# A change to a kernel

A Trainium2 kernel in raw Bass. Each change is traced through the code before it is run; then its result is given, and at the end why.

## The inputs

From the reference program:

~~~python
kernel_name = 'mk_recurrent_d1_jaxref_r8_2b962f'
~~~

The reference program's inputs, by name, type and shape:

~~~text
L0_attn_x: float32 [16, 256, 128]
L0_attn_wq: float32 [32, 4, 4]
L0_attn_wk: float32 [32, 4, 4]
L0_attn_wv: float32 [32, 4, 4]
L0_attn_wi: float32 [4, 384]
L0_attn_bi: float32 [4]
L0_attn_wf: float32 [4, 384]
L0_attn_bf: float32 [4]
L0_attn_ln_w: float32 [128]
L0_ffn_router_w: float32 [128, 8]
L0_ffn_router_b: float32 [8]
L0_ffn_w1: float32 [8, 128, 1024]
L0_ffn_b1: float32 [8, 1024]
L0_ffn_w2: float32 [8, 512, 128]
L0_ffn_b2: float32 [8, 128]
~~~

## The kernel

This version passes the check below. Parts that the changes do not touch are left out, as marked.

~~~python
import itertools
from contextlib import ExitStack
import concourse.bass as bass
from concourse import mybir
F32 = mybir.dt.float32
F32R = mybir.dt.float32r
BF16 = mybir.dt.bfloat16
I32 = mybir.dt.int32
ALU = mybir.AluOpType
ACT = mybir.ActivationFunctionType
AX = mybir.AxisListType
P = 128
def mlstm_moe_block(nc, x, wq, wk, wv, wi, bi, wf, bf, ln_w, router_w, router_b, w1, b1, w2, b2, out):
    B, S, D = x.shape
    NTOK = B * S
    T = NTOK // P
    NH = bi.shape[0]
    DH = D // NH
    DA = DH + 1
    E = w1.shape[0]
    H2 = w1.shape[2]
    HID = H2 // 2
    HC = HID // P
    R = B * NH
    NBLK = T + E - 1
    NX = 4
    CH = 3
    assert NBLK % CH == 0 and S == 2 * P and D == P and R == 64
    NCH = NBLK // CH
    XG = 8
    TG = T // XG
    NV = (T + 2) // 3
    DVE_VL = (3, 5, 7, 8, 10)
    GS = 8
    FORGET = 3
    PICK_BANK = (2, 3, 3, 4)
    PICK_COL = (0, 0, S, 0)
    NBS = B // 4
    RIGHTS = {0: ((1, 2), (1, 3))}
    RIGHTS.update({b: ((2 + (b - 1) // 4, (b - 1) % 4),) for b in range(1, 4 * (NBS - 2) + 1)})
    NEG = -1.0e30
    GROUPS = [(0, 4), (4, 4), (8, 4), (12, 4)]
    NPC = 8
    TP = T // NPC
    NSTEPS = 35
    SMALL = 27
    SQUARES_AT = {1: (0,), 2: (1,), 3: (2, 3), 4: (4,), 5: (5,), 6: (6, 7)}
    STEPS_AT = {2: 1, 3: 1, 4: 2, 5: 1, 6: 2, 7: 1, 8: 5, 9: 5, 10: 5, 11: 4, 12: 2, 13: 2, 14: 2, 15: 2}
    GAMMA_AT = {11: 0, 12: 1, 14: 2, 15: 3}
    LATE = 9
    JL = NBLK - LATE
    CL = JL // CH
    SOLO = 8
    PRODUCTS_AT = {33: (0, 1), 34: (2, 3), 35: (4, 5), 36: (6, 7)}
    ADDS_AT = {37: (5, 6, 7)}
    POOL_ADDS = (0, 1, 2, 3, 4)
    JOINS_AT = {37: (0,), 38: (1, 2), 39: (3, 4), 40: (5, 6, 7, 8)}
    TOKENS_AT = {CH * c + 1: (c,) for c in range(6)}
    TOKENS_AT.update({17: (6, 7), 18: (8,), 20: (9,), 22: (10,), 25: (11,), 28: (12,)})
    GATHERS_AT = {18 + i: (i,) for i in range(LATE)}
    ROWS_AT = {8: (0,), 9: (1, 2, 3)}
    assert JL % CH == 0
    SCAT_AT = [0, 0] + [b for b in range(2, 14) for _ in range(2 if b in (2, 3, 4, 5, 7, 9) else 3)]
    assert len(SCAT_AT) == T
    GT = 8
    EPS_LN = 1e-5
    EPS_N = 1e-8
    NL = E + 2 * NH
    VL = D + NL
    BIG = 3.0e38
    xs_dram = nc.dram_tensor("xs_sorted", (NBLK * P, D), F32).ap()
    y_dram = nc.dram_tensor("y_tokens", (NTOK, D), F32).ap()
    sx_dram = nc.dram_tensor("s_and_x", (NTOK, 2 * D), F32).ap()
    sx_t = sx_dram.rearrange("(b p k) c -> b p k c", p=P, k=2)
    out_rows = out.rearrange("b s d -> (b s) d")
    nrow_dram = nc.dram_tensor("negated_rows", (E, H2), F32).ap()
# ... lines 77 to 81 left out
    with ctx:
        def sb(name, shape, dt=F32):
            return ctx.enter_context(nc.sbuf_tensor(name, shape, dt))
        def sem(name):
            return ctx.enter_context(nc.semaphore(name))
        x_sb = sb("x_sb", [P, T, D])
        xn = sb("xn", [P, T, D])
        xnT = sb("xnT", [P, NTOK])
        u_all = sb("u_all", [P, T, NH, DA])
        w1_sb = sb("w1_sb", [P, E, H2])
        yg = xnT[:, :].rearrange("p (t d) -> p t d", d=D)
        u_flat = u_all[:, :, :, :].rearrange("p t h c -> p (t h c)")
        gx = u_flat[:, 0:LATE * 2 * D].rearrange("p (i c) -> p i c", c=2 * D)
        wc = sb("wc", [P, 3, H2])
        xsT = sb("xsT", [P, 2, D])
        w2_sb = sb("w2_sb", [P, E * HC * D])
        xs_sb = sb("xs_sb", [P, NX, CH, D])
        ident = sb("ident", [P, P])
        ident_bf = sb("ident_bf", [P, P], BF16)
        tril = sb("tril", [P, P], BF16)
        ones_bf = sb("ones_bf", [P, P], BF16)
        zeros = sb("zeros", [P, S])
        block4 = sb("block4", [P, P])
        center = sb("center", [P, NH, DH])
        triones = sb("triones", [P, S])
        maskn = sb("maskn", [P, NH, P], BF16)
# ... lines 108 to 112 left out
        rb_sb = sb("rb_sb", [P, NL])
        gamma = sb("gamma", [P, D])
        b2_sb = sb("b2_sb", [P, E, D])
        stats = sb("stats", [P, T, 6])
        mv = sb("mv", [P, T, 2])
        NR = 64
# ... lines 119 to 145 left out
        past_i = sb("past_i", [P, NBLK], I32)
        idx = sb("idx", [P, NBLK], I32)
        left = sb("left", [P, 4, S], BF16)
        sel = sb("sel", [P, NBS, S], BF16)
        lmask = sb("lmask", [P, 2, 4])
        rmask = sb("rmask", [P, 2, NH])
        right = sb("right", [P, NH, NBS, S], BF16)
        tm = sb("tm", [P, 2, R])
        dm = sb("dm", [P, 2, NH, 3, P])
# ... lines 155 to 157 left out
        spare = sb("spare", [P, 4])
        q_all = x_sb[:, :, :].rearrange("p t d -> p (t d)")
        dflat = dm[:, :, :, :, :].rearrange("p i h m s -> p (i h m s)")
        cflat = cm[:, :, :, :, :].rearrange("p i h m s -> p (i h m s)")
        lgt = cflat[:, 0:T * NL].rearrange("p (t c) -> p t c", c=NL)
        gtok = cflat[:, 512:1152].rearrange("p (n k r) -> p n k r", n=5, r=R)
        f_tok, i_tok, f_abs, f_exp, f_one = [gtok[:, n, :, :] for n in range(5)]
        mm, nrest = [cflat[R:P, 1152 + n * S:1152 + (n + 1) * S] for n in range(2)]
        parts = cflat[:, 2176:2560].bitcast(BF16).rearrange("p (n s) -> p n s", n=3)
        gs, ns = parts[0:R, :, :], parts[R:P, :, :]
        grest = dflat[0:R, 1024:1024 + S]
        fdiff = ffn[R:P, 8 * D:8 * D + S]
        pick = dflat[:, 1536:2304].bitcast(BF16).rearrange("p (j n m) -> p j n m", j=NBS, n=3)
        sq = xn[:, :, :].rearrange("p t (h d) -> p t h d", h=NH)
        ssum, den, rden, coef, nveps, na, nb_, ny, ny2 = [cflat[:, n * T * NH:(n + 1) * T * NH] for n in range(9)]
        lz = cflat[:, 9 * T * NH:9 * T * NH + LATE * D].rearrange("p (i d) -> p i d", d=D)
        ys_sb = ffn[:, 0:2 * CH * D].rearrange("p (i n d) -> p i n d", i=2, n=CH)
        yb = ffn[:, 6 * D:8 * D].rearrange("p (i d) -> p i d", i=2)
        sy = ffn[:, 8 * D:10 * D].rearrange("p (i d) -> p i d", i=2)
        sg = dflat[:, 0:2 * HID].rearrange("p (i c t) -> p i c t", i=2, c=HC)
        uT = dflat[:, 2 * HID:4 * HID].rearrange("p (i c t) -> p i c t", i=2, c=HC)
        last_rows = wc[0:E, 0, :]
        natbd = dflat[:, 0:3 * P].rearrange("p (n m) -> p n m", n=3)
        gates_raw = dflat[0:2 * NH, 3 * P:3 * P + 3 * D]
        head_bank = ctx.enter_context(nc.psum_tensor("head_bank", [P, NH, 512], F32))
        bank = [ctx.enter_context(nc.psum_tensor(f"bank{i}", [P, 512], F32)) for i in (0, 1, 6, 7)]
        bank[2:2] = [head_bank[:, h, :] for h in range(NH)]
        xT_bank = [bank[i] for i in (0, 1, 6, 7)]
        def rows_bank(j):
            return bank[4][:, 0:P] if j >= 2 else bank[7][:, (2 + j) * P:(3 + j) * P]
        s_x = [sem(f"s_x{i}") for i in range(XG)]
        s_small = sem("s_small")
# ... lines 190 to 231 left out
        s_yst = [sem(f"s_yst{i}") for i in range(NX)]
        s_yg = [sem(f"s_yg{i}") for i in range(NPC)]
        s_norm = sem("s_norm")
        s_sy = sem("s_sy")
        s_id = sem("s_id")
        s_fina = sem("s_fina")
        s_sum = sem("s_sum")
        s_sq = sem("s_sq")
        s_prod = sem("s_prod")
        s_out = sem("s_out")
        s_wsmall = sem("s_wsmall")
# ... lines 243 to 282 left out
        s_ut = sem("s_ut")
        s_ute = sem("s_ute")
        s_ind = sem("s_ind")
        s_tri = sem("s_tri")
        s_cnt0 = sem("s_cnt0")
        s_maskc = sem("s_maskc")
        s_lc = sem("s_lc")
        s_uones = sem("s_uones")
        s_xone = sem("s_xone")
        s_xr = sem("s_xr")
        s_gamma = sem("s_gamma")
        s_yz = sem("s_yz")
        s_gm = sem("s_gm")
        s_sx = sem("s_sx")
        s_gx = [sem(f"s_gx{i}") for i in range(LATE)]
        s_late = sem("s_late")
        s_finv = sem("s_finv")
        s_finp = sem("s_finp")
        s_fin = sem("s_fin")
        NSMALL = 7
        block = ctx.enter_context(nc.Block())
        @block.sync
        def _(sp):
            def pairs_of(rows, g):
                return rows[:, g * TP:(g + 1) * TP, :].rearrange("p (b k) d -> p b (k d)", k=2)
            for i in range(XG):
                sp.dma_start(x_sb[:, i * TG:(i + 1) * TG, :], x_t[:, i * TG:(i + 1) * TG, :]).then_inc(s_x[i], 16)
            sp.dma_start(last_rows, w1[:, D - 1, :]).then_inc(s_lr, 16)
            for e in range(E):
                sp.dma_start(w1_sb[:, e, :], w1[e]).then_inc(s_w1, 16)
# ... lines 313 to 318 left out
            sp.dma_start(rows_of_p[:, 0:whole * E * D].rearrange("p (n c) -> p n c", n=whole),
                         blank.unsqueeze(1).to_broadcast([P, whole, E * D])).then_inc(s_fill, 16)
            sp.dma_start(rows_of_p[:, whole * E * D:NBLK * D], blank[:, 0:NBLK * D - whole * E * D]).then_inc(s_fill, 16)
            sp.wait_ge(s_w1, 16 * E)
            sp.dma_start(w1_sb[P - 1:P, :, :], b1.unsqueeze(0)).then_inc(s_b1, 16)
            sp.wait_ge(s_sc, 6)
            sp.dma_start(w2_sb[:, :].rearrange("p (e c d) -> p e c d", e=E, c=HC),
                         w2.rearrange("e (c p) d -> p e c d", p=P)).then_inc(s_w2, 16)
            sp.wait_ge(s_fill, 32)
            sp.dma_start(b2_sb[:, :, :], b2.partition_broadcast(P)).then_inc(s_w2, 16)
            sp.wait_ge(s_zero, 1)
            sp.wait_ge(s_sc, 9)
            sp.dma_start(y_dram.rearrange("(p n) d -> p (n d)", p=P).rearrange("p (m c) -> p m c", c=S),
                         zeros[:, :].unsqueeze(1).to_broadcast([P, T * D // S, S])).then_inc(s_yz, 16)
            def s_rows(g):
                sp.wait_ge(s_gm, g + 1)
                b0, nb = GROUPS[g]
                for b in range(b0, b0 + nb):
                    sp.dma_start(sx_t[b][:, :, 0:D], xn[:, 2 * b:2 * b + 2, :]).then_inc(s_sx, 16)
            sp.wait_ge(s_scat, 16 * T)
            for c in range(NCH):
                if c >= NX:
                    sp.wait_ge(s_xsp, (c - NX + 1) * CH)
                    sp.wait_ge(s_idx, c - NX + 1)
                sp.dma_start(xs_sb[:, c % NX, :, :],
                             xs_dram[c * CH * P:(c + 1) * CH * P, :].rearrange("(n p) d -> p n d", p=P)).then_inc(s_xs[c % NX], 16)
                if c == NX + 1:
                    sp.wait_ge(s_sc, B)
                    for g in range(NPC):
                        sp.dma_start(pairs_of(x_sb, g), x_pairs[:, g * TP // 2:(g + 1) * TP // 2, :]).then_inc(s_xr, 16)
                if c == NX + 3:
                    sp.wait_ge(s_xr, 16 * NPC)
                    for b in range(B):
                        sp.dma_start(sx_t[b][:, :, D:2 * D], x_sb[:, 2 * b:2 * b + 2, :]).then_inc(s_sx, 16)
                for g in ROWS_AT.get(c, ()):
                    s_rows(g)
            for i in range(NX):
                sp.wait_ge(s_yst[i], 16 * CH * len(range(i, CL, NX)))
            for g in range(NPC):
                sp.dma_start(pairs_of(yg, g), y_t[:, g * TP // 2:(g + 1) * TP // 2, :]).then_inc(s_yg[g], 16)
            for g in range(NPC):
                if g in POOL_ADDS:
                    sp.wait_ge(s_finp, POOL_ADDS.index(g) + 1)
                else:
                    sp.wait_ge(s_finv, g + 1 - len([i for i in POOL_ADDS if i < g]))
                sp.dma_start(out_t[:, g * TP // 2:(g + 1) * TP // 2, :], pairs_of(yg, g)).then_inc(s_out, 16)
            sp.wait_ge(s_out, 16 * NPC)
            sp.wait_ge(s_fin, 16 * LATE)
        @block.gpsimd
        def _(pool):
            pool.memset(zeros[:, :], 0.0).then_inc(s_zero, 1)
            pool.memset(ident[:, :], 0.0).then_inc(s_const, 1)
            pool.memset(block4[:, :], 1.0).then_inc(s_const, 1)
            pool.memset(center[:, :, :], -1.0 / DH).then_inc(s_const, 1)
            pool.wait_ge(s_const, 3)
            pool.affine_select(out=ident[:, :], in_=ident[:, :], compare_op=ALU.not_equal, fill=1.0,
                               base=0, pattern=[[-1, P]], channel_multiplier=1).then_inc(s_const, 1)
# ... lines 376 to 378 left out
            pool.affine_select(out=center[:, :, :], in_=center[:, :, :], compare_op=ALU.is_ge, fill=0.0,
                               base=0, pattern=[[-DH, NH], [0, DH]], channel_multiplier=1).then_inc(s_const, 1)
            pool.wait_ge(s_const, 6)
            pool.affine_select(out=b4, in_=b4, compare_op=ALU.is_ge, fill=0.0,
                               base=3, pattern=[[4, P // 4], [0, 4]], channel_multiplier=-1).then_inc(s_const, 1)
            pool.affine_select(out=center[:, :, :], in_=center[:, :, :], compare_op=ALU.is_ge, fill=0.0,
                               base=DH - 1, pattern=[[DH, NH], [0, DH]], channel_multiplier=-1).then_inc(s_const, 1)
            pool.wait_ge(s_const, 8)
            idh = ident[:, :].rearrange("p (h d) -> p h d", h=NH)
            pool.tensor_tensor(center[:, :, :], center[:, :, :], idh, ALU.add).then_inc(s_const, 1)
            pool.wait_ge(s_wsmall, 16 * 6)
            for n in (2, 0, 1):
                pool.tensor_tensor(natbd[:, n, :].rearrange("p (g i) -> p g i", i=4),
                                   block4[:, :].rearrange("p (g i) -> p g i", i=4),
                                   nat[:, n, :].unsqueeze(1).to_broadcast([P, P // 4, 4]), ALU.mult).then_inc(s_nat, 1)
            def normalised(g):
                pool.wait_ge(s_rsq, g + 1)
                for t in (GS * g + 3, GS * g + 6, GS * g + 7):
                    pool.tensor_scalar(xn[:, t, :], x_sb[:, t, :], rstd[:, t:t + 1], nmr[:, t:t + 1],
                                       ALU.mult, ALU.add).then_inc(s_xnp, 1)
            normalised(0)
# ... lines 400 to 430 left out
            pool.wait_ge(s_small, 16 * 4)
            pool.tensor_scalar(gamma[:, :], gamma[:, :], 1.0, None, ALU.add).then_inc(s_gamma, 1)
            last_of_head = gamma[:, :].rearrange("p (h d) -> p h d", h=NH)[:, :, DH - 1:DH]
            pool.wait_ge(s_gamma, 1)
            pool.tensor_scalar(last_of_head, last_of_head, -1.0, None, ALU.mult).then_inc(s_gamma, 1)
            pool.wait_ge(s_nr, 16)
            pool.wait_ge(s_w1, 16 * E)
# ... lines 438 to 440 left out
            pool.wait_ge(s_xT, T // 4)
            pool.iota(xn[:, :, D - 1:D].bitcast(I32), [[P, T], [0, 1]], base=0, channel_multiplier=1).then_inc(s_id, 1)
            pool.wait_ge(s_id, 1)
            pool.wait_ge(s_fill, 32)
            pool.wait_ge(s_pos, 1)
            for t in range(T):
                if SCAT_AT[t] != (SCAT_AT[t - 1] if t else 0):
                    pool.wait_ge(s_sc, SCAT_AT[t])
                pool.indirect_dma_start(xs_dram, bass.IndirectOffsetOnAxis(ap=pos[:, t:t + 1], axis=0),
                                        xn[:, t, :], None).then_inc(s_scat, 16)
            def gather(i):
                pool.wait_ge(s_idx, (JL + i) // CH + 1)
                pool.indirect_dma_start(gx[:, i, :], None, sx_dram, bass.IndirectOffsetOnAxis(ap=idx[:, JL + i:JL + i + 1], axis=0),
                    bounds_check=NTOK - 1, oob_is_err=False).then_inc(s_gx[i], 16)
            def add_x(g):
                ts = slice(g * TP, (g + 1) * TP)
                pool.wait_ge(s_xr, 16 * NPC)
                pool.wait_ge(s_prod, g + 1)
                pool.tensor_tensor(yg[:, ts, :], yg[:, ts, :], x_sb[:, ts, :], ALU.add).then_inc(s_finp, 1)
            def scaled(g):
                ts = slice(GT * g, GT * (g + 1))
                pool.wait_ge(s_gamma, 2)
                pool.wait_ge(s_norm, SMALL + 2 * (g + 1))
                pool.tensor_tensor(xn[:, ts, :], xn[:, ts, :], gamma[:, :].unsqueeze(1).to_broadcast([P, GT, D]), ALU.mult).then_inc(s_gm, 1)
            pool.wait_ge(s_yz, 16)
            for j in range(JL):
                pool.wait_ge(s_ye, j + 1)
                pool.wait_ge(s_idx, j // CH + 1)
                pool.indirect_dma_start(y_dram, bass.IndirectOffsetOnAxis(ap=idx[:, j:j + 1], axis=0),
                    ys_sb[:, j // CH % 2, j % CH, :], None, bounds_check=NTOK - 1, oob_is_err=False).then_inc(s_yst[j // CH % NX], 16)
                if j in GAMMA_AT:
                    scaled(GAMMA_AT[j])
                for i in GATHERS_AT.get(j, ()):
                    pool.wait_ge(s_norm, NSTEPS)
                    pool.wait_ge(s_sx, 16 * 2 * B)
                    gather(i)
            for g in POOL_ADDS:
                add_x(g)
            pool.wait_ge(s_out, 16 * NPC)
            for i in range(LATE):
                pool.wait_ge(s_late, i + 1)
                pool.indirect_dma_start(out_rows, bass.IndirectOffsetOnAxis(ap=idx[:, JL + i:JL + i + 1], axis=0),
                    lz[:, i, :], None, bounds_check=NTOK - 1, oob_is_err=False).then_inc(s_fin, 16)
        @block.scalar
        def _(act):
            act.dma_start(nat[:, 2, :], wv.rearrange("h o i -> (h o) i")).then_inc(s_wsmall, 16)
            act.dma_start(gates_raw[0:NH, :], wf).then_inc(s_wsmall, 16)
            act.dma_start(gates_raw[NH:2 * NH, :], wi).then_inc(s_wsmall, 16)
            act.dma_start(wvl[:, D:D + E], router_w).then_inc(s_wsmall, 16)
            act.dma_start(nat[:, 0, :], wq.rearrange("h o i -> (h o) i")).then_inc(s_wsmall, 16)
            act.dma_start(nat[:, 1, :], wk.rearrange("h o i -> (h o) i")).then_inc(s_wsmall, 16)
            def rsqrt_start(g):
                gt = slice(GS * g, GS * (g + 1))
                act.wait_ge(s_var, g + 1)
                act.activation(ra[:, gt], veps[:, gt], ACT.Sqrt).then_inc(s_y0, 1)
            def normalised(g):
                act.wait_ge(s_rsq, g + 1)
                for t in (GS * g + 1, GS * g + 2, GS * g + 5):
                    act.activation(xn[:, t, :], x_sb[:, t, :], ACT.Identity, scale=rstd[:, t:t + 1],
                                   bias=nmr[:, t:t + 1]).then_inc(s_xna, 1)
            def xT_copy(q):
                act.wait_ge(s_xT, q + 1)
                act.activation(xnT[:, q * 512:(q + 1) * 512], xT_bank[q % 4][:, :], ACT.Copy).then_inc(s_xTe, 1)
            def evac_vl(c):
                n = min(3, T - 3 * c)
                act.wait_ge(s_vl, c + 1)
                src = bank[2 + c % 4][:, 0:n * VL].rearrange("p (t c) -> p t c", c=VL)
                act.activation(lgt[:, 3 * c:3 * c + n, :], src[:, :, D:VL], ACT.Copy)
                act.activation(u_all[:, 3 * c:3 * c + n, :, 1:DH],
                               src[:, :, 0:D].rearrange("p t (h d) -> p t h d", h=NH)[:, :, :, 0:DH - 1], ACT.Copy).then_inc(s_vla, 1)
            act.preload_act_table_set("sqrt_and_others")
            rsqrt_start(0)
            normalised(0)
            for n, v in ((0, router_b), (E, bf), (E + NH, bi)):
                act.dma_start(rb_sb[:, n:n + v.shape[0]], v.partition_broadcast(P)).then_inc(s_small, 16)
            act.dma_start(gamma[:, :], ln_w.partition_broadcast(P)).then_inc(s_small, 16)
            act.wait_ge(s_wT, 1)
            act.activation(wvl[:, 0:D], bank[4][:, P:2 * P], ACT.Copy).then_inc(s_wts, 1)
            act.activation(wvl[:, D + E:VL], bank[4][:, 2 * P:2 * P + 2 * NH], ACT.Copy).then_inc(s_wts, 1)
            act.activation(wqk[:, :], bank[4][:, 0:P], ACT.Copy, scale=float(DH) ** -0.5).then_inc(s_wts, 1)
            rsqrt_start(1)
            xT_copy(0)
# ... lines 523 to 543 left out
            def evac_q(c):
                act.wait_ge(s_q, c + 1)
                act.activation(q_all[:, c * 512:(c + 1) * 512], xT_bank[c % 4][:, :], ACT.Copy).then_inc(s_qe, 1)
# ... lines 547 to 560 left out
            def pick_copy(j, n):
                act.wait_ge(s_picked, j + 1)
                act.activation(sel[:, j:j + n, :].rearrange("p j s -> p (j s)"), bank[2 + j][:, 0:n * S], ACT.Copy).then_inc(s_sel, 1)
            def right_rows(j, h):
                act.activation(right[:, h, j, :], sel[:, j, :], ACT.Identity, scale=rmask[:, 0, h:h + 1],
                               bias=rmask[:, 1, h:h + 1]).then_inc(s_rt, 1)
            pick_copy(0, 1)
# ... lines 568 to 575 left out
            def forget_row():
                act.wait_ge(s_fd, 1)
                act.activation(fdiff, fdiff, ACT.Exp).then_inc(s_flr, 1)
            def decay(b, m):
                act.wait_ge(s_ld, 3 * b + m + 1)
                if b >= 2:
                    act.wait_ge(s_cm, 2 * (b - 1))
                act.activation(dm[:, b % 2, :, m, :], bank[(3 * b + m) % 2][:, :].rearrange("p (h t) -> p h t", h=NH),
                               ACT.Exp).then_inc(s_dm, 1)
            def evac_u(b):
                act.wait_ge(s_ut, b + 1)
                if b >= 1:
                    act.wait_ge(s_o, b)
                act.activation(uTs[:, :], bank[6][:, 0:S], ACT.Copy).then_inc(s_ute, 1)
            def outputs(b):
                act.wait_ge(s_o, b + 1)
                if b == FORGET:
                    act.activation(tm[:, :, :], bank[7][:, 3 * P:3 * P + 2 * R].rearrange("p (k r) -> p k r", k=2), ACT.Copy).then_inc(s_tm, 1)
                act.activation(u_all[:, 2 * b:2 * b + 2, :, 0:DH],
                               bank[7][:, 0:2 * D].rearrange("p (k h d) -> p k h d", k=2, h=NH), ACT.Copy).then_inc(s_oe, 1)
            def copy_w(j):
                e = act.value_load(bexp_i[0:1, j:j + 1], min_val=0, max_val=E - 1)
                if j >= 3:
                    act.wait_ge(s_h, j - 2)
                h0 = 0 if j >= SOLO else HID
                act.activation(wc[:, j % 3, h0:H2], w1_sb[:, bass.ds(e, 1), h0:H2], ACT.Copy).then_inc(s_wc, 1)
            def evac_xs(j):
                act.wait_ge(s_xsp, j + 1)
                if j >= 2:
                    act.wait_ge(s_h, j - 1)
                act.activation(xsT[0:P - 1, j % 2, :], bank[4][0:P - 1, 0:P], ACT.Copy).then_inc(s_xse, 1)
            def first_xs():
                act.wait_ge(s_xone, 1)
                act.wait_ge(s_xsp, 2)
                act.activation(xsT[0:P - 1, :, :].rearrange("p j t -> p (j t)"), bank[7][0:P - 1, 2 * P:4 * P], ACT.Copy).then_inc(s_xse, 2)
            def squares(i):
                ts = slice(4 * i, 4 * i + 4)
                act.wait_ge(s_scat, 16 * T)
                act.wait_ge(s_ut, B)
                act.wait_ge(s_lc, i + 1)
                act.activation(sq[:, ts, :, :], u_all[:, ts, :, 1:DA], ACT.Square).then_inc(s_sq, 1)
            def gate(j):
                act.wait_ge(s_hg, j + 1)
                if j >= 2:
                    act.wait_ge(s_uu, j - 1)
                act.activation(sg[:, j % 2, :, :].rearrange("p c t -> p (c t)"), bank[2 * (j % 2) + 1][:, :],
                               ACT.Sigmoid).then_inc(s_th, 1)
            def sigmoid(j):
                act.wait_ge(s_yb, j + 1)
                if j >= 2:
                    act.wait_ge(s_ye, j - 1)
                act.activation(sy[:, j % 2, :], yb[:, j % 2, :], ACT.Sigmoid).then_inc(s_sy, 1)
# ... lines 628 to 683 left out
        def _(dve):
            chain = [0]
            def link(ins, fill=None):
                chain[0] += 1
                ins.then_inc(s_chain, 1)
                if fill:
                    nxt = next(fill, None)
                    if nxt is not None:
                        chain[0] += 1
                        nxt.then_inc(s_chain, 1)
                dve.wait_ge(s_chain, chain[0])
            def rsqrt_steps(v):
                y, y2 = ny, ny2
                yield dve.tensor_scalar(na.bitcast(I32), v.bitcast(I32), 1, None, ALU.logical_shift_right)
                yield dve.tensor_scalar(y.bitcast(I32), na.bitcast(I32), -1.0, float(0x5F3759DF), ALU.mult, ALU.add)
                for _ in range(3):
                    yield dve.tensor_tensor(na, y, y, ALU.mult)
                    yield dve.scalar_tensor_tensor(nb_, na, -0.5, v, ALU.mult, ALU.mult)
                    yield dve.scalar_tensor_tensor(y2, nb_, 1.5, y, ALU.add, ALU.mult)
                    y, y2 = y2, y
                return y
            def stats_of(g, t0, t1):
                for t in range(GS * g + t0, GS * g + t1):
                    if t % TG == 0:
                        dve.wait_ge(s_x[t // TG], 16)
                    last = dve.bn_stats(stats[:, t, :], x_sb[:, t, :])
                return last
            def variance(g):
                gt = slice(GS * g, GS * (g + 1))
                for t in range(GS * g, GS * (g + 1)):
                    last = dve.bn_aggr(mv[:, t, :], stats[:, t, :])
                link(last)
                dve.tensor_scalar(veps[:, gt], mv[:, gt, 1], EPS_LN, None, ALU.add).then_inc(s_var, 1)
            def newton(g):
                gt = slice(GS * g, GS * (g + 1))
                dve.wait_ge(s_var, g + 1)
                dve.wait_ge(s_y0, g + 1)
                link(dve.reciprocal(ry[:, gt], ra[:, gt]))
                link(dve.tensor_tensor(rb_[:, gt], ry[:, gt], ry[:, gt], ALU.mult))
                link(dve.scalar_tensor_tensor(ry2[:, gt], rb_[:, gt], -0.5, veps[:, gt], ALU.mult, ALU.mult))
                link(dve.scalar_tensor_tensor(rstd[:, gt], ry2[:, gt], 1.5, ry[:, gt], ALU.add, ALU.mult))
                dve.scalar_tensor_tensor(nmr[:, gt], mv[:, gt, 0], -1.0, rstd[:, gt], ALU.mult, ALU.mult).then_inc(s_rsq, 1)
                dve.wait_ge(s_rsq, g + 1)
            def normalised(g):
                for t in (GS * g, GS * g + 4):
                    dve.tensor_scalar(xn[:, t, :], x_sb[:, t, :], rstd[:, t:t + 1], nmr[:, t:t + 1],
                                      ALU.mult, ALU.add).then_inc(s_xn, 1)
            def evac_vl(c):
                n = min(3, T - 3 * c)
                dve.wait_ge(s_vl, c + 1)
                src = bank[2 + c % 4][:, 0:n * VL].rearrange("p (t c) -> p t c", c=VL)
                dve.tensor_copy(lgt[:, 3 * c:3 * c + n, :], src[:, :, D:VL])
                dve.tensor_copy(u_all[:, 3 * c:3 * c + n, :, 1:DH],
                                src[:, :, 0:D].rearrange("p t (h d) -> p t h d", h=NH)[:, :, :, 0:DH - 1]).then_inc(s_vld, 1)
            dve.memset(b2_sb[:, :, :], 0.0).then_inc(s_pz, 1)
            dve.memset(dflat[:, 1536:2304], 0.0).then_inc(s_pz, 1)
# ... lines 740 to 761 left out
            evac_vl(10)
            dve.wait_ge(s_vla, NV - len(DVE_VL))
            dve.wait_ge(s_vld, len(DVE_VL))
            dve.wait_ge(s_small, 16 * 4)
            lv = lgt[:, :, :].rearrange("p (b k) c -> p b k c", k=2)
# ... lines 767 to 772 left out
            def route():
                yield dve.tensor_tensor(lg[:, :, :], lgt[:, :, 0:E], rb_sb[:, 0:E].unsqueeze(1).to_broadcast([P, T, E]), ALU.add)
                yield dve.tensor_reduce(rmax[:, :], lg[:, :, :], AX.X, ALU.max)
                yield dve.tensor_tensor(r1[:, :, :], lg[:, :, :], rmax[:, :].unsqueeze(2).to_broadcast([P, T, E]), ALU.is_equal)
                yield dve.tensor_tensor(lg[:, :, :], r1[:, :, :], desc8[:, :].unsqueeze(1).to_broadcast([P, T, E]), ALU.mult)
                yield dve.tensor_reduce(rmax[:, :], lg[:, :, :], AX.X, ALU.max)
# ... lines 779 to 782 left out
            dve.wait_ge(s_e, 2)
            dve.tensor_scalar(f_one, f_exp, 1.0, None, ALU.add).then_inc(s_e1, 1)
            dve.wait_ge(s_e1, 1)
            link(dve.scalar_tensor_tensor(f_exp, f_one, -1.0, f_exp, ALU.add, ALU.subtract), router)
# ... lines 787 to 794 left out
            dve.wait_ge(s_mm, 1)
            dve.tensor_scalar(ns[:, 0, :], mm, -1.0, None, ALU.mult).then_inc(s_ns, 1)
            dve.wait_ge(s_ns, 1)
            dve.scalar_tensor_tensor(nrest, mm, -1.0, ns[:, 0, :], ALU.mult, ALU.subtract).then_inc(s_nrest, 1)
# ... lines 799 to 807 left out
            dve.tensor_tensor(oh[:, :, :], rmax[:, :].unsqueeze(1).to_broadcast([P, E, T]),
                              desc8[:, :].unsqueeze(2).to_broadcast([P, E, T]), ALU.is_equal).then_inc(s_oh, 1)
            dve.wait_ge(s_oh, 1)
            dve.wait_ge(s_pz, 3)
# ... lines 812 to 827 left out
            link(dve.tensor_scalar(epad_i[:, :], ecount_i[:, :], 7, 7, ALU.logical_shift_right, ALU.logical_shift_left))
            link(dve.tensor_copy(epad[:, :], epad_i[:, :]))
            link(dve.tensor_tensor_scan(eend[:, 1:E + 1], epad[:, :], zeros[:, 0:E], 0.0, ALU.add, ALU.add))
            link(dve.tensor_tensor(edelta[:, :], eend[:, 0:E], upto[:, 0:E], ALU.subtract))
            def positions():
                dve.tensor_tensor(pos3[:, :, :], rank.rearrange("p (e t) -> p e t", e=E),
                                  edelta[:, :].unsqueeze(2).to_broadcast([P, E, T]), ALU.add).then_inc(s_rank, 1)
                dve.wait_ge(s_rank, 1)
                yield dve.tensor_tensor(pos3[:, :, :], pos3[:, :, :], oh[:, :, :], ALU.mult)
                yield dve.tensor_reduce(posf[:, :], pos3[:, :, :].rearrange("p e t -> p t e"), AX.X, ALU.add)
                dve.tensor_copy(pos[:, :], posf[:, :]).then_inc(s_pos, 1)
            def experts_of_blocks():
                yield dve.tensor_tensor(bcmp[:, :, :], blk_start[:, :].unsqueeze(2).to_broadcast([P, NBLK, E]),
                                        eend[:, 1:E + 1].unsqueeze(1).to_broadcast([P, NBLK, E]), ALU.is_ge)
                yield dve.tensor_reduce(bexp[:, :], bcmp[:, :, :], AX.X, ALU.add)
                yield dve.tensor_scalar(bexp[:, :], bexp[:, :], float(E - 1), None, ALU.min)
                dve.tensor_copy(bexp_i[:, :], bexp[:, :]).then_inc(s_bexp, 1)
                yield dve.tensor_tensor(vend[:, :], edelta[:, :], upto[:, 1:E + 1], ALU.add)
                yield dve.tensor_tensor(bcmp[:, :, :], blk_pos[:, :].unsqueeze(2).to_broadcast([P, NBLK, E]),
                                        vend[:, :].unsqueeze(1).to_broadcast([P, NBLK, E]), ALU.is_ge)
                yield dve.tensor_reduce(past[:, :], bcmp[:, :, :], AX.X, ALU.add)
                yield dve.tensor_tensor(past[:, :], past[:, :], bexp[:, :], ALU.subtract)
                yield dve.tensor_scalar(past_i[:, :], past[:, :], float(NTOK), None, ALU.mult)
            def copy_w(j):
                e = dve.value_load(bexp_i[0:1, j:j + 1], min_val=0, max_val=E - 1)
                if j >= 3:
                    dve.wait_ge(s_h, j - 2)
                dve.tensor_copy(wc[:, j % 3, 0:HID], w1_sb[:, bass.ds(e, 1), 0:HID]).then_inc(s_wv, 1)
            def weigh(b):
                dve.wait_ge(s_sc, b + 1)
                if b >= 2:
                    dve.wait_ge(s_ut, b - 1)
                for m0, m1 in ((0, 2), (2, 3)):
                    dve.wait_ge(s_dm, 3 * b + m1)
                    dve.tensor_tensor(cm[:, b % 2, :, m0:m1, :], dm[:, b % 2, :, m0:m1, :],
                                      head_bank[:, :, m0 * P:m1 * P].rearrange("p h (m t) -> p h m t", t=P), ALU.mult).then_inc(s_cm, 1)
            def left_rows(b):
                if b >= 4:
                    dve.wait_ge(s_ld, 3 * (b - 3))
                dve.tensor_scalar(left[:, b % 4, :], sel[:, b // 4, :], lmask[:, 0, b % 4:b % 4 + 1],
                                  lmask[:, 1, b % 4:b % 4 + 1], ALU.mult, ALU.add).then_inc(s_lf, 1)
            def last_columns(b):
                dve.wait_ge(s_oe, b + 2)
                rows = u_all[:, 2 * b:2 * b + 4, :, :]
                dve.tensor_reduce(rows[:, :, :, DH], rows[:, :, :, 1:DH], AX.X, ALU.add).then_inc(s_lc, 1)
            def attention():
                blocks = experts_of_blocks()
                for place in positions():
                    link(place)
                dve.tensor_scalar(left[:, 1, :], sel[:, 0, :], lmask[:, 0, 1:2], lmask[:, 1, 1:2], ALU.mult, ALU.add).then_inc(s_lf1, 1)
                left_rows(2)
                for b in range(B):
# ... lines 880 to 887 left out
                    if 2 <= b < 11:
                        step_of = next(blocks, None)
                        if step_of is not None:
                            link(step_of)
                    if b == B - 4:
                        dve.wait_ge(s_sub, 16 * E)
# ... lines 894 to 898 left out
            def normalise():
                pieces = [slice(4 * i, 4 * i + 4) for i in range(T // 4)]
                cols = [slice(4 * i * NH, (4 * i + 4) * NH) for i in range(T // 4)]
                rs = u_all[:, :, :, 0]
                dve.wait_ge(s_ut, B)
                for i, (ts, cs) in enumerate(zip(pieces, cols)):
                    dve.wait_ge(s_sq, i + 1)
                    yield dve.tensor_reduce(ssum[:, cs], sq[:, ts, :, :], AX.X, ALU.add)
                dve.wait_ge(s_tm, 1)
                d4 = den.rearrange("p (b k h) -> p b k h", k=2, h=NH)
                yield dve.scalar_tensor_tensor(den.rearrange("p (t h) -> p t h", h=NH), rs, -1.0, rs, ALU.mult, ALU.max)
                yield dve.tensor_tensor(d4, d4, tm[:, :, :].rearrange("p k (h b) -> p b k h", h=NH), ALU.max)
                yield dve.tensor_scalar(den, den, EPS_N, None, ALU.add)
                yield dve.reciprocal(rden, den)
                yield dve.scalar_tensor_tensor(ssum, ssum, 1.0 / DH, rden, ALU.mult, ALU.mult)
                yield dve.tensor_tensor(ssum, ssum, rden, ALU.mult)
                yield dve.tensor_scalar(nveps, ssum, EPS_LN, None, ALU.add)
                y = yield from rsqrt_steps(nveps)
                yield dve.tensor_tensor(coef, y, rden, ALU.mult)
                for ts, cs in zip(pieces, cols):
                    yield dve.tensor_tensor(sq[:, ts, :, :], u_all[:, ts, :, 1:DA],
                                            coef[:, cs].rearrange("p (t h) -> p t h", h=NH).unsqueeze(3).to_broadcast([P, 4, NH, DH]),
                                            ALU.mult)
            def step(steps, count=1):
                for _ in range(count):
                    dve.wait_ge(s_norm, norms[0])
                    ins = next(steps, None)
                    if ins is None:
                        return False
                    norms[0] += 1
                    ins.then_inc(s_norm, 1)
                return True
            norms = [0]
            def piece_product(g):
                ts = slice(g * TP, (g + 1) * TP)
                dve.wait_ge(s_yg[g], 16)
                dve.wait_ge(s_gm, len(GROUPS))
                dve.tensor_tensor(yg[:, ts, :], yg[:, ts, :], xn[:, ts, :], ALU.mult).then_inc(s_prod, 1)
            def piece_add(g):
                ts = slice(g * TP, (g + 1) * TP)
                dve.wait_ge(s_xr, 16 * NPC)
                dve.wait_ge(s_prod, g + 1)
                dve.tensor_tensor(yg[:, ts, :], yg[:, ts, :], x_sb[:, ts, :], ALU.add).then_inc(s_finv, 1)
            def join(i):
                dve.wait_ge(s_gx[i], 16)
                dve.wait_ge(s_ye, JL + i + 1)
                link(dve.tensor_tensor(lz[:, i, :], lz[:, i, :], gx[:, i, 0:D], ALU.mult))
                dve.tensor_tensor(lz[:, i, :], lz[:, i, :], gx[:, i, D:2 * D], ALU.add).then_inc(s_late, 1)
            def product(j):
                dve.wait_ge(s_th, j + 1)
                dve.wait_ge(s_h, j + 1)
                if j >= 2:
                    dve.wait_ge(s_yp, j - 1)
                flat = "p c t -> p (c t)"
                dve.tensor_tensor(uT[:, j % 2, :, :].rearrange(flat), bank[2 * (j % 2)][:, :], sg[:, j % 2, :, :].rearrange(flat),
                                  ALU.mult).then_inc(s_uu, 1)
            def add_bias(j):
                e = dve.value_load(bexp_i[0:1, j:j + 1], min_val=0, max_val=E - 1)
                dve.wait_ge(s_yp, j + 1)
                if j >= 2:
                    dve.wait_ge(s_ye, j - 1)
                dve.tensor_tensor(yb[:, j % 2, :].unsqueeze(1), bank[6 + j % 2][:, 0:D].unsqueeze(1), b2_sb[:, bass.ds(e, 1), :], ALU.add).then_inc(s_yb, 1)
            def silu(j):
                dve.wait_ge(s_yb, j + 1)
                dve.wait_ge(s_sy, j + 1)
                c = j // CH - 2
                if c >= 0 and j % CH == 0 and j < JL:
                    dve.wait_ge(s_yst[c % NX], 16 * CH * (c // NX + 1))
                gated = ys_sb[:, (j // CH) % 2, j % CH, :] if j < JL else lz[:, j - JL, :]
                dve.tensor_tensor(gated, sy[:, j % 2, :], yb[:, j % 2, :], ALU.mult).then_inc(s_ye, 1)
            def token_index(c):
                dve.wait_ge(s_xs[c % NX], 16 * (c // NX + 1))
                dve.tensor_tensor(idx[:, CH * c:CH * (c + 1)], xs_sb[:, c % NX, :, D - 1].bitcast(I32), past_i[:, CH * c:CH * (c + 1)],
                                  ALU.bitwise_or).then_inc(s_idx, 1)
            attention()
            dve.wait_ge(s_w2, 32)
            normals = normalise()
            for j in range(NBLK + 2):
                if 2 <= j < NBLK - 1:
                    if j + 1 < SOLO:
                        copy_w(j + 1)
                    step(normals, STEPS_AT.get(j, 0) // 2)
                if j >= NBLK - 1:
                    silu(j - 2)
                if 1 <= j < NBLK:
                    product(j)
                    if j == 1:
                        last_columns(B - 2)
                for c in TOKENS_AT.get(j, ()):
                    token_index(c)
                if 1 <= j <= NBLK:
                    add_bias(j - 1)
                if 2 <= j < NBLK - 1:
                    silu(j - 2)
                    step(normals, STEPS_AT.get(j, 0) - STEPS_AT.get(j, 0) // 2)
                for g in PRODUCTS_AT.get(j, ()):
                    piece_product(g)
                for g in ADDS_AT.get(j, ()):
                    piece_add(g)
                for i in JOINS_AT.get(j, ()):
                    join(i)
        @block.tensor
        def _(pe):
            def keep_warm(n, b):
                for _ in range(n):
                    pe.matmul(bank[b][:, 0:S], zeros[:, 0:P], zeros[:, :], start=True, stop=True)
            def transposes(q):
                if q >= 4:
                    pe.wait_ge(s_xTe, q - 3)
                if q in (2, 4):
                    keep_warm(1, (0, 1, 6, 7)[q % 4])
                pe.wait_ge(s_xn, q + 1)
                pe.wait_ge(s_xna, 3 * (q // 2) + (3 if q % 2 else 2))
                pe.wait_ge(s_xnp, 3 * (q // 2) + (3 if q % 2 else 1))
                for i in range(4):
                    last = pe.transpose(xT_bank[q % 4][:, i * P:(i + 1) * P], xn[:, 4 * q + i, :], ident[:, :])
                last.then_inc(s_xT, 1)
            def vl_free(c):
                if c in DVE_VL:
                    pe.wait_ge(s_vld, DVE_VL.index(c) + 1)
                else:
                    pe.wait_ge(s_vla, c - len([i for i in DVE_VL if i < c]) + 1)
            def values(q):
                pe.wait_ge(s_xTe, q + 1)
                for t in range(4 * q, 4 * q + 4):
                    c = t // 3
                    if t % 3 == 0 and c >= 4:
                        vl_free(c - 4)
                    last = pe.matmul(bank[2 + c % 4][:, t % 3 * VL:(t % 3 + 1) * VL], xnT[:, t * P:(t + 1) * P], wvl[:, :],
                                     start=True, stop=True)
                    if t % 3 == 2 or t == T - 1:
                        last.then_inc(s_vl, 1)
# ... lines 1031 to 1050 left out
            def queries(c):
                if c >= 4:
                    pe.wait_ge(s_qe, c - 3)
                else:
                    pe.wait_ge(s_xTe, T // 4)
                pe.matmul(xT_bank[c % 4][:, :], wqk[:, :], xnT[:, c * 512:(c + 1) * 512], start=True, stop=True).then_inc(s_q, 1)
# ... lines 1057 to 1089 left out
            def rowsT(j):
                if j % CH == 0:
                    pe.wait_ge(s_xs[j // CH % NX], 16 * (j // CH // NX + 1))
                if j >= 3:
                    pe.wait_ge(s_xse, j)
                pe.transpose(rows_bank(j), xs_sb[:, j // CH % NX, j % CH, 0:D], ident[:, :]).then_inc(s_xsp, 1)
            def log_decay(b, m):
                n = 3 * b + m
# ... lines 1098 to 1115 left out
            def scores(b):
                pe.wait_ge(s_qe, b // 2 + 1)
                if b >= 1:
                    pe.wait_ge(s_cm, 2 * b)
                for k in range(2):
                    for h in range(NH):
                        hs = slice(h * DH, (h + 1) * DH)
                        last = pe.matmul(head_bank[:, h, 2 * k * P:(2 + k) * P], xnT[hs, b * S + k * P:b * S + (k + 1) * P],
                                         q_all[hs, b * S + k * P:(b + 1) * S], start=True, stop=True)
                last.then_inc(s_sc, 1)
            def values_sum(b):
                if b >= 1:
                    pe.wait_ge(s_ute, b)
                else:
                    pe.wait_ge(s_qe, 7)
                for k in range(2):
                    pe.wait_ge(s_cm, 2 * b + k + 1)
                    for h in range(NH):
                        last = pe.matmul(bank[6][h * DH:(h + 1) * DH, k * P:S], u_all[:, 2 * b + k, h, 0:DH],
                                         cm[:, b % 2, h, 2 * k:2 + k, :].rearrange("p m t -> p (m t)"),
                                         start=(k == 0), stop=(k == 1))
                last.then_inc(s_ut, 1)
# ... lines 1138 to 1163 left out
            def down(j, e):
                pe.wait_ge(s_uu, j + 1)
                if j >= 2:
                    pe.wait_ge(s_yb, j - 1)
                for c in range(HC):
                    last = pe.matmul(bank[6 + j % 2][:, 0:D], uT[:, j % 2, c, :], w2_sb[:, bass.ds(e * (HC * D) + c * D, D)],
                                     start=(c == 0), stop=(c == HC - 1))
                last.then_inc(s_yp, 1)
# ... lines 1172 to 1222 left out
_INS = ["L0_attn_x", "L0_attn_wq", "L0_attn_wk", "L0_attn_wv", "L0_attn_wi", "L0_attn_bi", "L0_attn_wf", "L0_attn_bf",
        "L0_attn_ln_w", "L0_ffn_router_w", "L0_ffn_router_b", "L0_ffn_w1", "L0_ffn_b1", "L0_ffn_w2", "L0_ffn_b2"]
def kernel(**inputs):
# ... lines 1226 to 1231 left out
    for name in _INS:
        a = _np.ascontiguousarray(inputs[name])
        arrays[f"in_{name}"] = a
        args.append(nc.dram_tensor(f"in_{name}", a.shape, _mybir.dt.from_np(a.dtype), kind="ExternalInput").ap())
    shape = tuple(inputs["L0_attn_x"].shape)
    out = nc.dram_tensor("out_x", shape, _mybir.dt.float32, kind="ExternalOutput").ap()
# ... lines 1238 to 1241 left out
~~~

## The check

Each version is built for the chip and then run in the instruction-level simulator with its race detector on. The run must end, and the outputs must be finite and agree with the reference within bounds. A version can fail by a data race, a semaphore race, a deadlock, NaN or inf, wrong values, a read of memory that it has not written, or a refusal by the build. The simulator fills memory that was never written with NaN and refuses most reads of bytes that still belong to an earlier tile.

## Change 1, to the kernel above

~~~diff
--- before.py
+++ after.py
@@ -42,23 +42,22 @@
     GROUPS = [(0, 4), (4, 4), (8, 4), (12, 4)]
     NPC = 8
     TP = T // NPC
-    NSTEPS = 35
-    SMALL = 27
+    NSTEPS = 43
+    SMALL = 35
     SQUARES_AT = {1: (0,), 2: (1,), 3: (2, 3), 4: (4,), 5: (5,), 6: (6, 7)}
-    STEPS_AT = {2: 1, 3: 1, 4: 2, 5: 1, 6: 2, 7: 1, 8: 5, 9: 5, 10: 5, 11: 4, 12: 2, 13: 2, 14: 2, 15: 2}
-    GAMMA_AT = {11: 0, 12: 1, 14: 2, 15: 3}
-    LATE = 9
+    STEPS_AT = {2: 1, 3: 1, 4: 2, 5: 1, 6: 2, 7: 1, 8: 5, 9: 5, 10: 5, 11: 4}
+    STEPS_AT.update({j: 2 for j in range(12, 20)})
+    LATE = 18
     JL = NBLK - LATE
     CL = JL // CH
     SOLO = 8
-    PRODUCTS_AT = {33: (0, 1), 34: (2, 3), 35: (4, 5), 36: (6, 7)}
-    ADDS_AT = {37: (5, 6, 7)}
-    POOL_ADDS = (0, 1, 2, 3, 4)
-    JOINS_AT = {37: (0,), 38: (1, 2), 39: (3, 4), 40: (5, 6, 7, 8)}
+    PRODUCTS_AT = {25: (0,), 26: (1, 2), 27: (3, 4), 28: (5, 6, 7)}
+    ADDS_AT = {27: (0,), 29: (1, 2, 3), 30: (4, 5, 6), 31: (7,)}
+    JOINS_AT = {32 + i: (2 * i, 2 * i + 1) for i in range(9)}
     TOKENS_AT = {CH * c + 1: (c,) for c in range(6)}
-    TOKENS_AT.update({17: (6, 7), 18: (8,), 20: (9,), 22: (10,), 25: (11,), 28: (12,)})
-    GATHERS_AT = {18 + i: (i,) for i in range(LATE)}
-    ROWS_AT = {8: (0,), 9: (1, 2, 3)}
+    TOKENS_AT.update({16: (6,), 17: (7,), 18: (8,), 20: (9,), 23: (10,), 26: (11,), 28: (12,)})
+    GATHERS_AT = {18: (0,), 19: (1,)}
+    ROWS_AT = {9: (0, 1, 2, 3)}
     assert JL % CH == 0
     SCAT_AT = [0, 0] + [b for b in range(2, 14) for _ in range(2 if b in (2, 3, 4, 5, 7, 9) else 3)]
     assert len(SCAT_AT) == T
@@ -91,7 +90,7 @@
         w1_sb = sb("w1_sb", [P, E, H2])
         yg = xnT[:, :].rearrange("p (t d) -> p t d", d=D)
         u_flat = u_all[:, :, :, :].rearrange("p t h c -> p (t h c)")
-        gx = u_flat[:, 0:LATE * 2 * D].rearrange("p (i c) -> p i c", c=2 * D)
+        n_u = T * NH * DA // (2 * D)
         wc = sb("wc", [P, 3, H2])
         xsT = sb("xsT", [P, 2, D])
         w2_sb = sb("w2_sb", [P, E * HC * D])
@@ -170,7 +169,14 @@
         pick = dflat[:, 1536:2304].bitcast(BF16).rearrange("p (j n m) -> p j n m", j=NBS, n=3)
         sq = xn[:, :, :].rearrange("p t (h d) -> p t h d", h=NH)
         ssum, den, rden, coef, nveps, na, nb_, ny, ny2 = [cflat[:, n * T * NH:(n + 1) * T * NH] for n in range(9)]
-        lz = cflat[:, 9 * T * NH:9 * T * NH + LATE * D].rearrange("p (i d) -> p i d", d=D)
+        c_free = 9 * T * NH
+        r_flat = right[:, :, :, :].rearrange("p h j s -> p (h j s)").bitcast(F32)
+        gx = [u_flat[:, i * 2 * D:(i + 1) * 2 * D] if i < n_u else cflat[:, c_free + (i - n_u) * 2 * D:c_free + (i - n_u + 1) * 2 * D]
+              for i in range(LATE)]
+        c_free += (LATE - n_u) * 2 * D
+        n_r = NH * NBS * S // 2 // D
+        lz = [r_flat[:, i * D:(i + 1) * D] if i < n_r else cflat[:, c_free + (i - n_r) * D:c_free + (i - n_r + 1) * D]
+              for i in range(LATE)]
         ys_sb = ffn[:, 0:2 * CH * D].rearrange("p (i n d) -> p i n d", i=2, n=CH)
         yb = ffn[:, 6 * D:8 * D].rearrange("p (i d) -> p i d", i=2)
         sy = ffn[:, 8 * D:10 * D].rearrange("p (i d) -> p i d", i=2)
@@ -292,12 +298,10 @@
         s_xr = sem("s_xr")
         s_gamma = sem("s_gamma")
         s_yz = sem("s_yz")
-        s_gm = sem("s_gm")
         s_sx = sem("s_sx")
         s_gx = [sem(f"s_gx{i}") for i in range(LATE)]
         s_late = sem("s_late")
         s_finv = sem("s_finv")
-        s_finp = sem("s_finp")
         s_fin = sem("s_fin")
         NSMALL = 7
         block = ctx.enter_context(nc.Block())
@@ -331,7 +335,7 @@
             sp.dma_start(y_dram.rearrange("(p n) d -> p (n d)", p=P).rearrange("p (m c) -> p m c", c=S),
                          zeros[:, :].unsqueeze(1).to_broadcast([P, T * D // S, S])).then_inc(s_yz, 16)
             def s_rows(g):
-                sp.wait_ge(s_gm, g + 1)
+                sp.wait_ge(s_norm, SMALL + 2 * (g + 1))
                 b0, nb = GROUPS[g]
                 for b in range(b0, b0 + nb):
                     sp.dma_start(sx_t[b][:, :, 0:D], xn[:, 2 * b:2 * b + 2, :]).then_inc(s_sx, 16)
@@ -357,10 +361,7 @@
             for g in range(NPC):
                 sp.dma_start(pairs_of(yg, g), y_t[:, g * TP // 2:(g + 1) * TP // 2, :]).then_inc(s_yg[g], 16)
             for g in range(NPC):
-                if g in POOL_ADDS:
-                    sp.wait_ge(s_finp, POOL_ADDS.index(g) + 1)
-                else:
-                    sp.wait_ge(s_finv, g + 1 - len([i for i in POOL_ADDS if i < g]))
+                sp.wait_ge(s_finv, g + 1)
                 sp.dma_start(out_t[:, g * TP // 2:(g + 1) * TP // 2, :], pairs_of(yg, g)).then_inc(s_out, 16)
             sp.wait_ge(s_out, 16 * NPC)
             sp.wait_ge(s_fin, 16 * LATE)
@@ -450,37 +451,29 @@
                                         xn[:, t, :], None).then_inc(s_scat, 16)
             def gather(i):
                 pool.wait_ge(s_idx, (JL + i) // CH + 1)
-                pool.indirect_dma_start(gx[:, i, :], None, sx_dram, bass.IndirectOffsetOnAxis(ap=idx[:, JL + i:JL + i + 1], axis=0),
+                pool.indirect_dma_start(gx[i], None, sx_dram, bass.IndirectOffsetOnAxis(ap=idx[:, JL + i:JL + i + 1], axis=0),
                     bounds_check=NTOK - 1, oob_is_err=False).then_inc(s_gx[i], 16)
-            def add_x(g):
-                ts = slice(g * TP, (g + 1) * TP)
-                pool.wait_ge(s_xr, 16 * NPC)
-                pool.wait_ge(s_prod, g + 1)
-                pool.tensor_tensor(yg[:, ts, :], yg[:, ts, :], x_sb[:, ts, :], ALU.add).then_inc(s_finp, 1)
-            def scaled(g):
-                ts = slice(GT * g, GT * (g + 1))
-                pool.wait_ge(s_gamma, 2)
-                pool.wait_ge(s_norm, SMALL + 2 * (g + 1))
-                pool.tensor_tensor(xn[:, ts, :], xn[:, ts, :], gamma[:, :].unsqueeze(1).to_broadcast([P, GT, D]), ALU.mult).then_inc(s_gm, 1)
+            pool.drain()
             pool.wait_ge(s_yz, 16)
             for j in range(JL):
+                if j in (6, 12):
+                    pool.drain()
                 pool.wait_ge(s_ye, j + 1)
                 pool.wait_ge(s_idx, j // CH + 1)
                 pool.indirect_dma_start(y_dram, bass.IndirectOffsetOnAxis(ap=idx[:, j:j + 1], axis=0),
                     ys_sb[:, j // CH % 2, j % CH, :], None, bounds_check=NTOK - 1, oob_is_err=False).then_inc(s_yst[j // CH % NX], 16)
-                if j in GAMMA_AT:
-                    scaled(GAMMA_AT[j])
                 for i in GATHERS_AT.get(j, ()):
                     pool.wait_ge(s_norm, NSTEPS)
                     pool.wait_ge(s_sx, 16 * 2 * B)
                     gather(i)
-            for g in POOL_ADDS:
-                add_x(g)
+            for i in range(2, LATE):
+                gather(i)
+            pool.drain()
             pool.wait_ge(s_out, 16 * NPC)
             for i in range(LATE):
                 pool.wait_ge(s_late, i + 1)
                 pool.indirect_dma_start(out_rows, bass.IndirectOffsetOnAxis(ap=idx[:, JL + i:JL + i + 1], axis=0),
-                    lz[:, i, :], None, bounds_check=NTOK - 1, oob_is_err=False).then_inc(s_fin, 16)
+                    lz[i], None, bounds_check=NTOK - 1, oob_is_err=False).then_inc(s_fin, 16)
         @block.scalar
         def _(act):
             act.dma_start(nat[:, 2, :], wv.rearrange("h o i -> (h o) i")).then_inc(s_wsmall, 16)
@@ -919,6 +912,11 @@
                     yield dve.tensor_tensor(sq[:, ts, :, :], u_all[:, ts, :, 1:DA],
                                             coef[:, cs].rearrange("p (t h) -> p t h", h=NH).unsqueeze(3).to_broadcast([P, 4, NH, DH]),
                                             ALU.mult)
+                dve.wait_ge(s_gamma, 2)
+                for ts in pieces:
+                    yield dve.tensor_tensor(sq[:, ts, :, :], sq[:, ts, :, :],
+                                            gamma[:, :].rearrange("p (h d) -> p h d", h=NH).unsqueeze(1).to_broadcast([P, 4, NH, DH]),
+                                            ALU.mult)
             def step(steps, count=1):
                 for _ in range(count):
                     dve.wait_ge(s_norm, norms[0])
@@ -932,7 +930,7 @@
             def piece_product(g):
                 ts = slice(g * TP, (g + 1) * TP)
                 dve.wait_ge(s_yg[g], 16)
-                dve.wait_ge(s_gm, len(GROUPS))
+                dve.wait_ge(s_norm, NSTEPS)
                 dve.tensor_tensor(yg[:, ts, :], yg[:, ts, :], xn[:, ts, :], ALU.mult).then_inc(s_prod, 1)
             def piece_add(g):
                 ts = slice(g * TP, (g + 1) * TP)
@@ -942,8 +940,8 @@
             def join(i):
                 dve.wait_ge(s_gx[i], 16)
                 dve.wait_ge(s_ye, JL + i + 1)
-                link(dve.tensor_tensor(lz[:, i, :], lz[:, i, :], gx[:, i, 0:D], ALU.mult))
-                dve.tensor_tensor(lz[:, i, :], lz[:, i, :], gx[:, i, D:2 * D], ALU.add).then_inc(s_late, 1)
+                link(dve.tensor_tensor(lz[i], lz[i], gx[i][:, 0:D], ALU.mult))
+                dve.tensor_tensor(lz[i], lz[i], gx[i][:, D:2 * D], ALU.add).then_inc(s_late, 1)
             def product(j):
                 dve.wait_ge(s_th, j + 1)
                 dve.wait_ge(s_h, j + 1)
@@ -964,7 +962,7 @@
                 c = j // CH - 2
                 if c >= 0 and j % CH == 0 and j < JL:
                     dve.wait_ge(s_yst[c % NX], 16 * CH * (c // NX + 1))
-                gated = ys_sb[:, (j // CH) % 2, j % CH, :] if j < JL else lz[:, j - JL, :]
+                gated = ys_sb[:, (j // CH) % 2, j % CH, :] if j < JL else lz[j - JL]
                 dve.tensor_tensor(gated, sy[:, j % 2, :], yb[:, j % 2, :], ALU.mult).then_inc(s_ye, 1)
             def token_index(c):
                 dve.wait_ge(s_xs[c % NX], 16 * (c // NX + 1))
~~~

### Trace

1. The hunks in order.
 - Schedule constants: NSTEPS 43, SMALL 35, LATE 18, new STEPS_AT, PRODUCTS_AT, ADDS_AT, JOINS_AT, TOKENS_AT, GATHERS_AT, ROWS_AT; GAMMA_AT and POOL_ADDS go.
 - `n_u` replaces the 3-D `gx`; the late buffers become lists over `u_flat`, `r_flat` (the `right` tensor) and `cflat`.
 - `s_gm` and `s_finp` are removed; `s_gx` grows to 18 semaphores.
 - SP: `s_rows` waits on `s_norm`; output stores wait on `s_finv`.
 - Pool: `add_x` and `scaled` go, drains are added, gathers 2..17 move after the block loop.
 - DVE: eight gamma products join `normalise`; `piece_product`, `join` and `silu` follow the new names.

2. Sizes. GROUPS covers 16 batches, so B = 16, R = 64 gives NH = 4, and DH = 32, DA = 33, S = 256, T = 32. NBLK = 32 + E - 1 must be a multiple of 3; E = 8 (`desc8` is compared against E columns) gives NBLK = 39, NCH = 13. Now JL = 39 - 18 = 21 and CL = 7, so `assert JL % CH == 0` holds.

3. Do the late buffers fit? `u_flat` has 32*4*33 = 4224 floats, so n_u = 16. gx[16] and gx[17] take cflat 1152 to 1664. `right` is 4*4*256 BF16 = 2048 floats, so n_r = 16; lz[16] and lz[17] take cflat 1664 to 1920. `cm` is indexed `cm[:, b % 2, h, 2 * k:2 + k, :]`, and `parts` already slices cflat up to 2560. The regions are disjoint and inside.

4. Are the reused bytes dead? lz[0] is first written by `silu(21)`, on DVE at j = 23. `right` feeds the decay matmuls, and `weigh` waits `s_dm`, which ACT raises after `act.wait_ge(s_ld, 3 * b + m + 1)`. Each read of `right` is thus ordered before DVE leaves attention (part of attention and log_decay is left out). gx over `u_all` is written only after `pool.wait_ge(s_norm, NSTEPS)`, and every normalise read of `u_all` lies at or below step 35. No overlap is visible.

5. The step count. Eight reductions, seven operations on den, ssum and nveps, eleven from `rsqrt_steps` (2 + 9), and one coef give 27. Eight products give 35 = SMALL, and eight gamma products give 43 = NSTEPS. STEPS_AT sums to 8 for j = 2..7, 19 for j = 8..11, and 16 for j = 12..19: 43. `step` waits for `norms[0]` before each, so the in-place gamma product is ordered after the plain product. The wait of the removed `scaled`, `pool.wait_ge(s_gamma, 2)`, reappears as `dve.wait_ge(s_gamma, 2)`. Group g covers tiles 8g..8g+7, which is two gamma pieces, so `SMALL + 2 * (g + 1)` is exact.

6. Removed waits. The output stores waited on two semaphores; now all adds run on DVE in order g = 0..7 (27, 29, 30, 31), and the wait `s_finv >= g + 1` matches. `piece_product` replaces `s_gm` by `s_norm >= 43`. `add_x` held `s_xr`, which `piece_add` keeps. These close.

7. TOKENS_AT. The base is `{CH * c + 1: (c,) for c in range(6)}`: keys 1, 4, 7, 10, 13, 16 with chunks 0, 1, 2, 3, 4, 5. The update is `{16: (6,), 17: (7,), 18: (8,), 20: (9,), 23: (10,), 26: (11,), 28: (12,)}`. Does key 16 collide? It does: `dict.update` replaces `(5,)` with `(6,)`. The old update started at key 17, so it did not collide. After the change chunk 5 appears in no entry.

8. Effect on `s_idx`. The printed increment is the one in `token_index`. Calls: chunks 0..4 at j = 1, 4, 7, 10, 13 give 5; j = 16 gives 6 (chunk 6); j = 17 gives 7; j = 18 gives 8; j = 20 gives 9; j = 23 gives 10; j = 26 gives 11; j = 28 gives 12. The final value is 12 where 13 is expected. idx columns 15, 16, 17 are never written by printed code.

9. Does SP stall on this? At c = 9 it waits `s_idx >= 6`, met at j = 16; c = 10 needs 7, c = 11 needs 8, c = 12 needs 9, met at j = 20. The `s_rows` calls at c = 9 finish their waits by j = 19, and chunk 10 is not wanted until j = 23. SP then gets past the loop.

10. Pool, block scatters. j = 15 waits `s_idx >= 15 // 3 + 1 = 6`, which chunk 6 satisfies instead of chunk 5. It then uses `idx[:, 15:16]`, unwritten bytes, as int32 offsets. The fill is a NaN pattern; read as an integer it may well lie beyond `bounds_check=NTOK - 1`, and `oob_is_err=False` then drops the rows without an error. How the simulator treats such an int32 offset is not settled by the code. If it goes on, blocks 15..17 lose their rows in `y_dram`, which was zeroed, so values would be wrong too. j = 20 waits 7, which is met.

11. Does DVE block before the end? At j = 25 `piece_product(0)` waits `s_yg[0]`. SP issues that load after `s_yst` totals for seven chunks, the last scatter being j = 20, whose `s_ye >= 21` is met at DVE j = 22. SP also needs `s_xsp >= 27` for c = 12; the up-projection of block 26 only needs `product(24)` done for its bank, so transposing block 26 need not wait for DVE (the PE loop is left out). No cycle is visible here.

12. Pool, late gathers. `gather(i)` waits `s_idx >= (21 + i) // 3 + 1`. i = 0 needs 8, i = 2 needs 8, i = 3 needs 9, i = 12 needs 12, i = 14 needs 35 // 3 + 1 = 12. i = 15 needs 36 // 3 + 1 = 13. The total is 12, so Pool stops there for good. On DVE, `JOINS_AT` has j = 39 → (14, 15); `join(15)` waits `s_gx[15] >= 16`, which never comes. SP waits `s_fin` at 16 * 18 and never ends. A later `token_index` cannot help, since none remains.

13. Weighing. The stall at `gather(15)` holds on every schedule. The offset read at block 15 happens earlier in time and is the rival finding, as a read of unwritten memory, but such memory is filled rather than refused and the offsets are bounds-checked without error. The forecast is that the run reaches Pool's `s_idx >= 13` wait and hangs.

Verdict before the run: it deadlocks (chance of passing: 3 in 100).

### Result

The version read memory that it had not written, or went out of bounds.

~~~text
RuntimeError: Attempt to read data for sbuf tensor idx (id: 62) accessed memory that's uninitialized
~~~

## Trying a fix

Steps 7, 8 and 10 found this: key 16 loses chunk 5, so the uninitialized bytes of `idx` are columns 15 to 17, and Pool's block 15 likely reads the first. The repair must restore chunk 5 before chunk 6; naming both under key 16 keeps the new timetable.

~~~diff
--- before.py
+++ after.py
@@ -56,5 +56,5 @@
     JOINS_AT = {32 + i: (2 * i, 2 * i + 1) for i in range(9)}
     TOKENS_AT = {CH * c + 1: (c,) for c in range(6)}
-    TOKENS_AT.update({16: (6,), 17: (7,), 18: (8,), 20: (9,), 23: (10,), 26: (11,), 28: (12,)})
+    TOKENS_AT.update({16: (5, 6), 17: (7,), 18: (8,), 20: (9,), 23: (10,), 26: (11,), 28: (12,)})
     GATHERS_AT = {18: (0,), 19: (1,)}
     ROWS_AT = {9: (0, 1, 2, 3)}
~~~

All 13 chunks now get an index in order, so `s_idx` ends at 13, which `gather(15)` needs, and chunk 5 is written before count 6 lets block 15 go. Chunk 6 is loaded once `s_idx` is 3, so waiting for it at j = 16 closes no cycle. The remaining risk is a fault that the early stop hid, in the reused late buffers or the new gamma steps; their printed counts and sizes agree. Chance of passing: 87 in 100.

The patched version passed the check.

The run confirms that the patch cures the fault; it ran in the simulator and not on a chip. It adds no wait but the one inside the restored `token_index` call, and gives up no part of the change. The hidden faults that the forecast feared did not show. "Chunk 6 is loaded once `s_idx` is 3" leaves out a wait: at c = 6 SP first waits for `s_xsp` to reach 9. No other printed schedule dict loses a key.

## Why change 1 failed

The check itself names the deciding rule: a read of memory that was never written fails the version. Pool's wait on `s_idx` guards column 15 only while the increments come from chunks 0, 1, 2 and so on without a gap. Before the change they did, because the update began at key 17 and left chunk 5 in place.

A chip would be harmed too (not run): three blocks would scatter with stale offsets, and by the count Pool's later wait for 13 could never be met, since only 12 increments exist.

The trace in hindsight. Steps 7, 8 and 10 hold and decide the case; step 13 ranked them wrongly. It let the read go on because "such memory is filled rather than refused and the offsets are bounds-checked without error". That assumed that the fill is the only treatment, and that `oob_is_err=False` excuses the reading of the offsets; that flag concerns rows addressed out of bounds, not the offset operand. The check lists "a read of memory that it has not written" as a failure of its own. In Pool's program order block 15 comes before `gather(15)`, so its read had to be ranked first. The stall at 13 against 12 is correctly counted but lies behind it; the patched version has 13 increments and the run ended.

Step 11 speaks of "the up-projection of block 26" while the PE loop is left out; that part is unsupported, and the step's "No cycle is visible here" leans on it, though the verdict does not.

To carry over. When a schedule is a dict merged by `update`, expand it and check that every chunk still appears once, in the order that the waits count on. A counting semaphore cannot tell which chunk raised it, so a later chunk can release the wait for a skipped one; here that gives a read of an unwritten slot before the missing count is felt.
